# A change to a kernel

A Trainium2 kernel in raw Bass. Each change is traced through the code before it is run; then its result is given, and at the end why.

## The inputs

From the reference program:

~~~python
kernel_name = 'mk_vit_tower_d1_tok_img1024_r4_00c221'
~~~

The reference program's inputs, by name, type and shape:

~~~text
x: float32 [64, 3, 84, 84]
L0_tok_pixel_masks: float32 [4, 1, 168, 168]
L0_tok_conv_w: float32 [256, 3, 14, 14]
L0_tok_class_emb: float32 [256]
L0_tok_la_ln_q_g: float32 [256]
L0_tok_la_ln_q_b: float32 [256]
L0_tok_la_wq: float32 [256, 256]
L0_tok_la_ln_kv_g: float32 [256]
L0_tok_la_ln_kv_b: float32 [256]
L0_tok_la_wkv: float32 [256, 512]
L0_tok_la_proj_w: float32 [256, 256]
L0_tok_la_proj_b: float32 [256]
L0_tok_ga_ln_q_g: float32 [256]
L0_tok_ga_ln_q_b: float32 [256]
L0_tok_ga_wq: float32 [256, 256]
L0_tok_ga_ln_kv_g: float32 [256]
L0_tok_ga_ln_kv_b: float32 [256]
L0_tok_ga_wkv: float32 [256, 512]
L0_tok_ga_proj_w: float32 [256, 256]
L0_tok_ga_proj_b: float32 [256]
L0_tok_mod_w: float32 [256, 256]
L0_tok_mod_b: float32 [256]
L0_attn_Wq: float32 [2, 256, 256]
L0_attn_Wk: float32 [2, 256, 256]
L0_attn_Wv: float32 [2, 256, 256]
L0_attn_Wb: float32 [2, 256, 8]
L0_attn_Wo: float32 [2, 256, 256]
L0_attn_onorm_w: float32 [2, 32]
L0_attn_norm1_w: float32 [2, 256]
L0_attn_norm2_w: float32 [2, 256]
L0_attn_Wg: float32 [2, 256, 1408]
L0_attn_Wd: float32 [2, 704, 256]
L0_attn_final_norm_w: float32 [256]
L0_ffn_w_gate: float32 [704, 256]
L0_ffn_w_up: float32 [704, 256]
L0_ffn_w_down: float32 [256, 704]
~~~

## The kernel

This version passes the check below. Parts that the changes do not touch are left out, as marked.

~~~python
from contextlib import ExitStack
import concourse.bass as bass
from concourse import mybir
ALU = mybir.AluOpType
ACT = mybir.ActivationFunctionType
AX = mybir.AxisListType
F32 = mybir.dt.float32
I32 = mybir.dt.int32
P = 128
C = 256
CH = C // P
H = 8
DH = C // H
HP = P // DH
IMGS = 64
SLOTS = 5
NT = IMGS * SLOTS
NW = 4 * IMGS
NP_ = 9
HD = 5
KC, KP = 5, 120
GRP = 3 * P
LAYERS = 2
INTER = 704
FC = 6
HALVES = 2
NG = 20
PJ = 5
NB = NG // 2
EPS_LN, EPS_RMS = 1e-5, 1e-6
SCALE = C ** -0.5
(V_CLS, V_LQG, V_LQB, V_LKG, V_LKB, V_LPB, V_GQG, V_GQB, V_GKG, V_GKB, V_GPB, V_MB, V_N1, V_N2, V_FW,
 V_ON) = (0, 2, 4, 6, 8, 10, 12, 14, 16, 18, 20, 22, 24, 28, 32, 34)
NVEC = 36
T_KV, T_Q, T_PR, T_GQ, T_GKV, T_GP, T_MOD = 0, 1024, 1536, 2048, 2560, 3584, 4096
NTW = 4608
L_Q, L_K, L_VB, L_B, L_O, L_G, L_D = 0, 512, 1024, 1552, 1568, 2080, 4896
NLW = 6432
K_ID, K_BLK, K_AP, K_IC, K_LV, K_L0T = 0, 128, 256, 384, 416, 576
NK = 608
X_BANK, H_BANK = (4, 5, 0), (4, 0, 2)
LEVELS = 5
NBW = INTER // 16
ROUND_HALF = 1.5 * 2 ** 22
TIE_DOWN = 1.0 - 2.0 ** -22
def build(nc, xp, cw_d, vec_d, wt_d, wl_d, wf_d, cst_d, out):
    ctx = ExitStack()
    with ctx:
        def sb(name, shape, dt=F32):
            return ctx.enter_context(nc.sbuf_tensor(name, shape, dt))
# ... lines 51 to 89 left out
        xT = sb("xT", [P, CH, NT])
# ... lines 91 to 94 left out
        sg = cwb[:, 1280:1920].rearrange("p (j n) -> p j n", j=CH)
        rs = cwb[:, 1920:1920 + NT]
        xg = big[0:KP, :].rearrange("p (g k n) -> p g k n", g=6, k=KC)
        apm = big[:, 0:NG * P].rearrange("p (g n) -> p g n", g=NG)
# ... lines 99 to 107 left out
        oT = big[:, 10240:10880].rearrange("p (j n) -> p j n", j=CH)
# ... lines 109 to 112 left out
        bt = pf[:, 3840:4480].rearrange("p (j n) -> p j n", j=CH)
        sf = wf[:, :]
        kh = sf[:, 0:640].rearrange("p (j n) -> p j n", j=CH)
        kbq = sf[:, 640:1920].rearrange("p (a j n) -> p a j n", a=2, j=CH)
        act = sf[:, 1920:3840].rearrange("p (i n) -> p i n", i=FC)
        vf = wt[:, :]
        vs = vf[:, 0:640].rearrange("p (g n) -> p g n", g=NG)
        tb = vf[:, 640:660]
        bv = vf[:, 704:1344].rearrange("p (g n) -> p g n", g=NG)
        tc_ = vf[:, 1344:1984].rearrange("p (g n) -> p g n", g=NG)
        yc = vf[:, 1984:2624].rearrange("p (g n) -> p g n", g=NG)
        uc = vf[:, 2624:3264].rearrange("p (g n) -> p g n", g=NG)
        osb = vf[:, 3264:3904].rearrange("p (g n) -> p g n", g=NG)
        osq = vf[:, 3904:4544].rearrange("p (g n) -> p g n", g=NG)
        oss = sb("oss", [P, NG])
        h1 = sb("h1", [P, 3, C])
        xn = pf[:, 0:3 * C].rearrange("p (t n) -> p t n", t=3)
        stt = sb("stt", [P, 3, 6])
        mv = sb("mv", [P, 3, 2])
        rs3 = sb("rs3", [P, 3])
        xqT = pf[:, 3 * C:3 * C + CH * NT].rearrange("p (c n) -> p c n", c=CH)
        hh = big[:, 0:3 * INTER].rearrange("p (t n) -> p t n", t=3)
        sgu = big[:, 3 * INTER:4 * INTER]
        hqT = big[:, 3072:3072 + FC * NT].rearrange("p (i n) -> p i n", i=FC)
        qa = sb("qa", [P, 2, 48 * 16])
        qs = sb("qs", [P, 3, 48])
        ps = ctx.enter_context(nc.psum_tensor("ps", [P, 8, 512], F32))
        def bank32(b, r):
            return ps[r, b, 0:NT].rearrange("p (g n) -> p g n", n=32)
        def half(x, q, b):
            return x[32 * q:32 * q + 32, NB * b:NB * (b + 1), :].rearrange("p g n -> p (g n)")
        ident = cst[:, K_ID:K_ID + P]
        blk = cst[:, K_BLK:K_BLK + P]
# ... lines 146 to 149 left out
        def tw(at):
            return wt[:, at:at + 512].rearrange("p (c n) -> p c n", c=CH)
        def lw(at, n=C, c=CH):
            return wl[:, at:at + c * n].rearrange("p (c n) -> p c n", c=c)
        wvb = wl[:, L_VB:L_VB + 528].rearrange("p (c j n) -> p c j n", c=CH, j=2)
        wb = lw(L_B, H)
        wg = lw(L_G, 2 * INTER)
        wd = lw(L_D, C, FC)
        once = """sqsum vprod_low cw vecs consts tokw ffnw cwc wkvg ones conv copied squared xsum red_mm red mean_mm centered
            csq var_mm rstd lnq q_mm q kv_mm k_used v_kept stat_mm rk score softmax attn vprod agg aggr_t aggT
            proj_mm loc kvb_mm kvb cls_mm cls_c cls_v cls_n gq_mm u ga_mean ga_c ga_sq ga_var ga_rs ga_n ga_s ga_max
            ga_e ga_sum ga_gv ga_agg ga_proj h0 mod_mm x_mean x_c x_sq x_var x_rs wq wq_t wqT
            zeros fin_sq fin_ms fin_rs fin_y h1_t h1 stats rs3 xn xq xq_t xqT gu_mm gate hh hq hq_t hqT
            out_mm outs stored"""
        EACH = {
            "lwa": 16, "lwb": 16, "x": 4, "n_sq": 2, "n_ms": 2, "n_rs": 4, "h": 4, "k_mm": 1, "q2_mm": 1, "bt_mm": 1,
            "v_mm": 1, "silu": 10, "ss_mm": 2, "rkq": 4, "kq": 5, "wbx": 1, "ap_mm": 3, "ap": 3, "y_mm": 2 * (LEVELS - 1), "pairs": 8, "y": 2 * (LEVELS - 1),
            "z_mm": 2 * (LEVELS - 1), "tp": 2 * (LEVELS - 1), "t": 0, "u1_mm": 2, "u1": 2, "u1_two": 2, "r_mm": 2, "b2": 4, "u2_mm": 2, "u2": 2, "u2_two": 2,
            "o_mm": 2, "osq": 2, "oss": 2, "ors": 2, "on": 1, "o_t": 1, "oT": 3, "wo_mm": 2, "up_mm": FC, "sg": FC,
            "act": FC, "dn_mm": 2,
        }
        S = {n: ctx.enter_context(nc.semaphore("s_" + n)) for n in (*once.split(), *EACH)}
        s_x = [ctx.enter_context(nc.semaphore(f"s_patches{g}")) for g in range(6)]
        s_dq = ctx.enter_context(nc.semaphore("s_quant_step"))
        blk_ = ctx.enter_context(nc.Block())
        def load_layer(sp, l, what):
            if what == 0:
                sp.dma_start(wl[:, 0:L_G], wl_d[l, :, 0:L_G]).then_inc(S["lwa"], 16)
            else:
                sp.dma_start(wl[:, L_G:NLW], wl_d[l, :, L_G:NLW]).then_inc(S["lwb"], 16)
        @blk_.sync
        def _(sp):
# ... lines 182 to 193 left out
            for l in range(1, LAYERS):
                sp.wait_ge(S["wo_mm"], EACH["wo_mm"] * (l - 1) + 2)
                load_layer(sp, l, 0)
                sp.wait_ge(S["dn_mm"], EACH["dn_mm"] * (l - 1) + 2)
# ... lines 198 to 205 left out
        def _(pool):
# ... lines 207 to 209 left out
            for g in range(6):
                pool.wait_ge(s_x[g], 16)
                hf = g // 3
                for a in range(3):
# ... lines 214 to 217 left out
                    if n and not (g % 3 == 0 and a == 1):
                        pool.wait_ge(S["xsum"], n)
                    nc.gpsimd.tensor_tensor(xs[:, hf], old, new, ALU.add).then_inc(S["xsum"], 1)
                    n += 1
            for g in range(6):
# ... lines 223 to 236 left out
            pool.wait_ge(S["wq_t"], 9)
            nc.gpsimd.memset(act[0:64, FC - 1, :], 0.0).then_inc(S["zeros"], 1)
            for l in range(LAYERS):
                pool.wait_ge(S["lwa"], EACH["lwa"] * l + 16)
                if l:
                    pool.wait_ge(S["bt_mm"], l)
                nc.gpsimd.tensor_copy(wbx[:, :, :, :].rearrange("p c h d -> p (c h) d"),
                                      wb.rearrange("p c h -> p (c h)").unsqueeze(2).broadcast_to([P, CH * H, DH])
                                      ).then_inc(S["wbx"], 1)
        def rsqrt(act_, out_, in_, sem, eps, scale=1.0, k=None, layer=None):
            nc.scalar.activation(out_, in_, ACT.Ln, bias=eps, scale=scale).then_inc(S[sem], 1)
            act_.wait_ge(S[sem], k if layer is None else EACH[sem] * layer + k)
            nc.scalar.activation(out_, out_, ACT.Exp, scale=-0.5).then_inc(S[sem], 1)
        @blk_.scalar
        def _(act_):
            nc.scalar.preload_act_table_set("natural_log_exp_and_others")
            def copy_group(g):
                for c in range(CH):
                    i = 2 * g + c
                    act_.wait_ge(S["conv"], i + 1)
                    nc.scalar.copy(pecT[:, c, g * GRP:(g + 1) * GRP], ps[:, i % 4, 0:GRP]).then_inc(S["copied"], 1)
            def square_group(g):
                if g == 3:
                    act_.wait_ge(S["stat_mm"], 1)
                for c in range(CH):
                    act_.wait_ge(S["copied"], 2 * g + c + 1)
                    nc.scalar.activation(sq[:, c, g % 3 * GRP:(g % 3 + 1) * GRP], pecT[:, c, g * GRP:(g + 1) * GRP],
                                         ACT.Square).then_inc(S["squared"], 1)
            copy_group(0)
            square_group(0)
            act_.wait_ge(S["cls_c"], 1)
            nc.scalar.activation(clsv[:, 2:4], clsv[:, 0:2], ACT.Square).then_inc(S["cls_v"], 1)
            copy_group(1)
            square_group(1)
# ... lines 271 to 278 left out
            def red_sq(hf):
                if hf:
                    act_.wait_ge(S["var_mm"], hf)
                act_.wait_ge(S["centered"], hf + 1)
                nc.scalar.activation(redq[:, :, :], redc[:, :, :], ACT.Square).then_inc(S["csq"], 1)
            def red_rs(hf):
                act_.wait_ge(S["var_mm"], hf + 1)
                if hf:
                    act_.wait_ge(S["lnq"], 4 * hf)
                rsqrt(act_, rsr[:, :], ps[:, 5, 128:256], "rstd", EPS_LN, k=2 * hf + 1)
            def q_copy(hf):
                act_.wait_ge(S["q_mm"], hf + 1)
                nc.scalar.copy(q_sb[:, hf, :], ps[:, 5, 256:512]).then_inc(S["q"], 1)
            def rk_half(hf):
                act_.wait_ge(S["stat_mm"], hf + 1)
                rsqrt(act_, rk[:, hf, :], ps[:, 7 - hf, 0:NP_], "rk", EPS_LN, k=2 * hf + 1)
            def keep_v(un):
                hf, uu = divmod(un, 5)
                n = min(2, NP_ - 2 * uu)
                act_.wait_ge(S["kv_mm"], un + 1)
                nc.scalar.copy(v_sb[:, hf, 2 * uu:2 * uu + n, :],
                               ps[:, 2 + un % 2, 0:n * C].rearrange("p (n c) -> p n c", n=n)
                               ).then_inc(S["v_kept"], 1)
# ... lines 302 to 333 left out
            act_.wait_ge(S["softmax"], 3)
            nc.scalar.activation(sc[:, 0], sc[:, 0], ACT.Exp, scale=SCALE).then_inc(S["score"], 1)
            for un in range(5, 10):
                keep_v(un)
            act_.wait_ge(S["softmax"], 8)
            nc.scalar.activation(sc[:, 1], sc[:, 1], ACT.Exp, scale=SCALE).then_inc(S["score"], 1)
            act_.wait_ge(S["ga_c"], 1)
            nc.scalar.activation(lga2[:, :, :], lga[:, :, :], ACT.Square).then_inc(S["ga_sq"], 1)
            act_.wait_ge(S["ga_var"], 1)
            rsqrt(act_, rsg, ps[:, 1, 0:NW], "ga_rs", EPS_LN, k=1)
            act_.wait_ge(S["ga_max"], 2)
            nc.scalar.activation(ge[:, :, :, :], ge[:, :, :, :], ACT.Exp, scale=SCALE).then_inc(S["ga_e"], 1)
            weights_out(0, 6)
            act_.wait_ge(S["x_c"], 1)
            nc.scalar.activation(sqx[:, :, :], xT[:, :, :], ACT.Square).then_inc(S["x_sq"], 1)
            weights_out(6, 9)
            act_.wait_ge(S["x_var"], 1)
            rsqrt(act_, rs[:, :], ps[:, 1, 0:NT], "x_rs", EPS_LN, k=1)
            def norm(l, half):
                act_.wait_ge(S["x"], EACH["x"] * l + 2 + 2 * half)
                nc.scalar.activation(sqx[:, :, :], xT[:, :, :], ACT.Square).then_inc(S["n_sq"], 1)
                act_.wait_ge(S["n_ms"], EACH["n_ms"] * l + half + 1)
                rsqrt(act_, rs[:, :], ps[:, 0, 0:NT], "n_rs", EPS_RMS, k=2 * half + 1, layer=l)
            def layer(l):
# ... lines 358 to 363 left out
                for a in range(2):
                    act_.wait_ge(S["silu"], EACH["silu"] * l + a + 1)
                    nc.scalar.activation(kqsq[:, a], skq[:, a], ACT.Square).then_inc(S["silu"], 1)
                act_.wait_ge(S["bt_mm"], EACH["bt_mm"] * l + 1)
                nc.scalar.activation(bt[:, :, :], ps[:, 5:7, 0:NT], ACT.Tanh, scale=0.5).then_inc(S["silu"], 1)
                act_.wait_ge(S["v_mm"], EACH["v_mm"] * l + 1)
                for pj0, n, src in ((0, 2, ps[:, 7, 0:264]), (2, 2, ps[:, 0, 0:264]), (4, 1, ps[:, 7, 264:396])):
# ... lines 371 to 382 left out
                for lev in range(1, LEVELS):
                    for b in range(2):
                        act_.wait_ge(S["y_mm"], EACH["y_mm"] * l + 2 * (lev - 1) + b + 1)
                        if lev > 1:
                            act_.wait_ge(S["z_mm"], EACH["z_mm"] * l + 2 * (lev - 2) + b + 1)
                        nc.scalar.copy(yc[:, NB * b:NB * (b + 1), :], bank32(4 + b, slice(0, P))).then_inc(S["y"], 1)
                for b in range(2):
                    act_.wait_ge(S["u1_mm"], EACH["u1_mm"] * l + b + 1)
                    nc.scalar.copy(half(uc, 0, b), ps[0:32, 4 + b, 0:NT]).then_inc(S["u1"], 1)
                for b in range(2):
                    act_.wait_ge(S["u2_mm"], EACH["u2_mm"] * l + b + 1)
                    nc.scalar.copy(half(uc, 1, b), ps[32:64, 4 + b, 0:NT]).then_inc(S["u2"], 1)
                for b in range(2):
                    act_.wait_ge(S["o_mm"], EACH["o_mm"] * l + b + 1)
                    nc.scalar.activation(osq[:, NB * b:NB * (b + 1), :].rearrange("p g n -> p (g n)"),
                                         ps[:, 6 + b, 0:NT], ACT.Square).then_inc(S["osq"], 1)
                act_.wait_ge(S["oss"], EACH["oss"] * l + 2)
                rsqrt(act_, oss[:, :], oss[:, :], "ors", EPS_RMS, scale=1.0 / DH, k=1, layer=l)
                norm(l, 1)
                nc.scalar.preload_act_table_set("silu_and_others")
                for i in range(FC):
                    act_.wait_ge(S["up_mm"], EACH["up_mm"] * l + i + 1)
                    if i >= 2:
                        act_.wait_ge(S["act"], EACH["act"] * l + i - 1)
                    if i < FC - 1:
                        nc.scalar.activation(sg[:, i % 2, :], ps[:, i % 3, 0:NT], ACT.Silu).then_inc(S["sg"], 1)
                    else:
                        nc.scalar.activation(sg[64:P, i % 2, :], ps[0:64, i % 3, 0:NT], ACT.Silu).then_inc(S["sg"], 1)
            for l in range(LAYERS):
                layer(l)
                nc.scalar.preload_act_table_set("natural_log_exp_and_others")
            act_.wait_ge(S["x"], EACH["x"] * LAYERS + 2)
            nc.scalar.activation(sqx[:, :, :], xT[:, :, :], ACT.Square).then_inc(S["fin_sq"], 1)
            act_.wait_ge(S["fin_ms"], 1)
            rsqrt(act_, rs[:, :], ps[:, 0, 0:NT], "fin_rs", EPS_RMS, k=1)
# ... lines 418 to 424 left out
            def x_across(p):
                n = P if p < 2 else 64
                act_.wait_ge(S["xq_t"], p + 1)
                nc.scalar.copy(xqT[:, :, P * p:P * p + n],
                               ps[:, X_BANK[p], 0:2 * n].rearrange("p (c n) -> p c n", c=2)).then_inc(S["xqT"], 1)
            def gate(p):
                n = P if p < 2 else 64
                act_.wait_ge(S["gu_mm"], p + 1)
                if p:
                    act_.wait_ge(S["hh"], p)
                b = 4 * (p % 2)
                nc.scalar.activation(sgu[0:n, :].rearrange("p (a n) -> p a n", a=2), ps[0:n, b:b + 2, 0:352],
                                     ACT.Silu).then_inc(S["gate"], 1)
            def h_across(p):
                n = P if p < 2 else 64
                b = H_BANK[p]
                act_.wait_ge(S["hq_t"], p + 1)
                nc.scalar.copy(hqT[:, 0:4, P * p:P * p + n],
                               ps[:, b, 0:4 * n].rearrange("p (k n) -> p k n", k=4)).then_inc(S["hqT"], 1)
                nc.scalar.copy(hqT[:, 4, P * p:P * p + n], ps[:, b + 1, 0:n]).then_inc(S["hqT"], 1)
                nc.scalar.copy(hqT[0:64, 5, P * p:P * p + n], ps[0:64, b + 1, n:2 * n]).then_inc(S["hqT"], 1)
# ... lines 446 to 455 left out
        def _(dve):
            v = nc.vector
            steps = [0]
            def step(ins):
                steps[0] += 1
                ins.then_inc(s_dq, 1)
                dve.wait_ge(s_dq, steps[0])
            def quant_scale(src, k=0):
                p, nb = src.shape[0], src.shape[1] // 16
                am, scl, ri = (qs[0:p, 3 * k + i, 0:nb] for i in range(3))
                step(v.tensor_reduce(am, src.rearrange("p (b n) -> p b n", n=16), AX.X, ALU.max,
                                     apply_absolute_value=True))
                step(v.tensor_scalar(scl, am, 1.0 / 6.0, 1e-12, ALU.mult, ALU.max))
                step(v.reciprocal(ri, scl))
                step(v.tensor_scalar(ri, ri, TIE_DOWN, None, ALU.mult))
            def quant_step(src, k=0):
                p, nb = src.shape[0], src.shape[1] // 16
                r, m = (qa[0:p, 2 * k + i, 0:16 * nb] for i in range(2))
                step(v.tensor_tensor(r.rearrange("p (b n) -> p b n", n=16), src.rearrange("p (b n) -> p b n", n=16),
                                     qs[0:p, 3 * k + 2, 0:nb].unsqueeze(2).broadcast_to([p, nb, 16]), ALU.mult))
                step(v.tensor_scalar(m.bitcast(I32), r.bitcast(I32), 0x7F800000, None, ALU.bitwise_and))
                step(v.tensor_scalar(m, m, 1.0, ROUND_HALF, ALU.max, ALU.mult))
            def quant_round(src, done, k=0):
                p, nb = src.shape[0], src.shape[1] // 16
                r, m = (qa[0:p, 2 * k + i, 0:16 * nb] for i in range(2))
                step(v.tensor_tensor(r, r, m, ALU.add))
                step(v.tensor_tensor(r, r, m, ALU.subtract))
                v.tensor_tensor(src.rearrange("p (b n) -> p b n", n=16), r.rearrange("p (b n) -> p b n", n=16),
                                qs[0:p, 3 * k + 1, 0:nb].unsqueeze(2).broadcast_to([p, nb, 16]), ALU.mult
                                ).then_inc(S[done], 1)
                dve.wait_ge(S[done], quantized.setdefault(done, 0) + 1)
                quantized[done] += 1
            def quantize(src, done):
                quant_scale(src)
                quant_step(src)
                quant_round(src, done)
            def weights(piece, part):
                src = wf[:, piece * INTER:(piece + 1) * INTER]
                if part == 0:
                    if piece == 0:
                        dve.wait_ge(S["ffnw"], 16)
                    quant_scale(src)
                elif part == 1:
                    quant_step(src)
                else:
                    quant_round(src, "wq")
            quantized = {}
            dve.wait_ge(S["cw"], 16)
            v.tensor_reduce(cmean[:, :], cw[:, :, :], AX.X, ALU.add).then_inc(S["cwc"], 1)
            dve.wait_ge(S["cwc"], 1)
            v.tensor_scalar(cmean[:, :], cmean[:, :], 1.0 / C, None, ALU.mult).then_inc(S["cwc"], 1)
            dve.wait_ge(S["cwc"], 2)
            v.tensor_tensor(cwc[:, :, :], cw[:, :, :], cmean[:, :].unsqueeze(2).broadcast_to([KP, KC, C]),
# ... lines 509 to 522 left out
            dve.wait_ge(S["cls_n"], 2)
            v.tensor_tensor(clsv[:, 6:8], clsv[:, 6:8], vec[:, V_GQB:V_GQB + 2], ALU.add).then_inc(S["cls_n"], 1)
            for piece in range(1):
                for part in range(3):
# ... lines 527 to 533 left out
            def red_a(hf):
                cols = slice(hf * P, (hf + 1) * P)
                dve.wait_ge(S["red_mm"], hf + 1)
                v.tensor_scalar(redT[:, :, cols], ps[:, 4, 0:C].rearrange("p (c n) -> p c n", c=2), 1.0 / NP_, None,
                                ALU.mult).then_inc(S["red"], 1)
            def red_b(hf):
                cols = slice(hf * P, (hf + 1) * P)
                dve.wait_ge(S["mean_mm"], hf + 1)
                dve.wait_ge(S["red"], hf + 1)
                v.tensor_tensor(redc[:, :, :], redT[:, :, cols],
                                ps[:, 5, 0:P].unsqueeze(1).broadcast_to([P, CH, P]), ALU.subtract
                                ).then_inc(S["centered"], 1)
            def red_c(hf):
                dve.wait_ge(S["rstd"], 2 * hf + 2)
                dve.wait_ge(S["centered"], hf + 1)
                if hf:
                    dve.wait_ge(S["q_mm"], hf)
                for c in range(CH):
                    v.scalar_tensor_tensor(lnq[:, c, :], redc[:, c, :], vec[:, V_LQG + c:V_LQG + c + 1], rsr[:, :],
                                           ALU.mult, ALU.mult).then_inc(S["lnq"], 1)
                dve.wait_ge(S["lnq"], 4 * hf + 2)
                for c in range(CH):
                    v.tensor_scalar(lnq[:, c, :], lnq[:, c, :], vec[:, V_LQB + c:V_LQB + c + 1], None,
                                    ALU.add).then_inc(S["lnq"], 1)
            ku = [0]
            def k_signal(ins):
                ku[0] += 1
                ins.then_inc(S["k_used"], 1)
            def scores_bias(hf):
                dve.wait_ge(S["q"], hf + 1)
                dve.wait_ge(S["kvb"], 1)
                if ku[0]:
                    dve.wait_ge(S["k_used"], ku[0])
                else:
                    dve.wait_ge(S["u"], 3)
                k_signal(v.tensor_tensor(prod[:, 0, :], q_sb[:, hf, :], kvb[:, 0:C], ALU.mult))
                dve.wait_ge(S["k_used"], ku[0])
                k_signal(v.tensor_reduce(qkb[:, hf, :], prod[:, 0, :].rearrange("p (h d) -> p h d", h=H), AX.X,
                                         ALU.add))
            def scores(un):
                hf, uu = divmod(un, 5)
                n = min(2, NP_ - 2 * uu)
                dve.wait_ge(S["kv_mm"], un + 1)
                dve.wait_ge(S["k_used"], ku[0])
                v.tensor_tensor(prod[:, 0:n, :], ps[:, un % 2, 0:n * C].rearrange("p (n c) -> p n c", n=n),
                                q_sb[:, hf, :].unsqueeze(1).broadcast_to([P, n, C]), ALU.mult
                                ).then_inc(S["k_used"], 1)
                ku[0] += 1
                dve.wait_ge(S["k_used"], ku[0])
                k_signal(v.tensor_reduce(sc[:, hf, 2 * uu:2 * uu + n, :].rearrange("p n h -> p (n h)"),
                                         prod[:, 0:n, :].rearrange("p n (h d) -> p (n h) d", h=H), AX.X, ALU.add))
            def softmax_a(hf):
                def nh(x):
                    return x.unsqueeze(1).broadcast_to([P, NP_, H])
# ... lines 588 to 600 left out
                def nh(x):
                    return x.unsqueeze(1).broadcast_to([P, NP_, H])
# ... lines 603 to 630 left out
            def local(hf):
                dve.wait_ge(S["aggr_t"], hf + 1)
                if hf:
                    dve.wait_ge(S["proj_mm"], hf)
                v.tensor_copy(aggT[:, :, :], ps[:, 4, 0:C].rearrange("p (c n) -> p c n", c=2)).then_inc(S["aggT"], 1)
                dve.wait_ge(S["proj_mm"], hf + 1)
                cols = slice(hf * P, (hf + 1) * P)
                for c in range(CH):
                    v.scalar_tensor_tensor(locT[:, c, cols], ps[:, 5, c * P:(c + 1) * P],
                                           vec[:, V_LPB + c:V_LPB + c + 1], redT[:, c, cols], ALU.add, ALU.add
                                           ).then_inc(S["loc"], 1)
# ... lines 642 to 697 left out
            for c in range(CH):
                v.tensor_scalar(lga[:, c, :], lga[:, c, :], vec[:, V_GKB + c:V_GKB + c + 1], None,
                                ALU.add).then_inc(S["ga_n"], 1)
            gs = ps[:, 2, :].rearrange("p (j w t) -> p j w t", j=CH, w=4)
            gvp = ps[:, 3, :].rearrange("p (j w t) -> p j w t", j=CH, w=4)
            dve.wait_ge(S["ga_s"], 1)
            v.tensor_reduce(gmx[:, :, :], gs.rearrange("p j w t -> p j t w"), AX.X, ALU.max).then_inc(S["ga_max"], 1)
            dve.wait_ge(S["ga_max"], 1)
            v.tensor_tensor(ge[:, :, :, :], gs, gmx[:, :, :].unsqueeze(2).broadcast_to([P, CH, 4, IMGS]),
                            ALU.subtract).then_inc(S["ga_max"], 1)
            dve.wait_ge(S["mod_mm"], 1)
            for j in range(CH):
                v.tensor_scalar(hT0[:, j, 0:NW], ps[:, 6, j * NW:(j + 1) * NW], vec[:, V_MB + j:V_MB + j + 1], None,
                                ALU.add).then_inc(S["h0"], 1)
            dve.wait_ge(S["ga_e"], 1)
            v.tensor_reduce(gsum[:, :, :], ge[:, :, :, :].rearrange("p j w t -> p j t w"), AX.X, ALU.add
# ... lines 714 to 726 left out
            for j in range(CH):
                v.tensor_scalar(hT0[:, j, NW:NT], ps[:, 7, j * IMGS:(j + 1) * IMGS], vec[:, V_CLS + j:V_CLS + j + 1],
                                vec[:, V_GPB + j:V_GPB + j + 1], ALU.add, ALU.add).then_inc(S["h0"], 1)
            dve.wait_ge(S["x_mean"], 1)
            dve.wait_ge(S["h0"], 4)
# ... lines 732 to 735 left out
            for c in range(CH):
                v.tensor_tensor(xT[:, c, :], xT[:, c, :], rs[:, :], ALU.mult).then_inc(S["x"], 1)
            def normed(l, half, at):
                dve.wait_ge(S["n_rs"], EACH["n_rs"] * l + 2 * half + 2)
                dve.wait_ge(S["x"], EACH["x"] * l + 2 + 2 * half)
                for c in range(CH):
                    w = vec[:, at + 2 * l + c:at + 2 * l + c + 1]
                    v.scalar_tensor_tensor(hT[:, c, :], xT[:, c, :], w, rs[:, :], ALU.mult, ALU.mult
                                           ).then_inc(S["h"], 1)
            def layer(l):
                normed(l, 0, V_N1)
                dve.wait_ge(S["silu"], EACH["silu"] * l + 10)
                v.scalar_tensor_tensor(bv[:, :, :], tb.unsqueeze(2).broadcast_to([P, NG, DH]), 1.0, vs[:, :, :],
                                       ALU.add, ALU.mult).then_inc(S["kq"], 1)
                dve.wait_ge(S["rkq"], EACH["rkq"] * l + 2)
                v.tensor_tensor(kh[:, :, :], skq[:, 0], rkq[:, 0], ALU.mult).then_inc(S["kq"], 1)
# ... lines 752 to 755 left out
                v.tensor_tensor(kbq[:, 1], skq[:, 1], rkq[:, 1], ALU.mult).then_inc(S["kq"], 1)
                v.tensor_copy(ttc[:, :, :], ic.unsqueeze(1).broadcast_to([P, NG, 32])).then_inc(S["kq"], 1)
                def pairs(b):
                    g = slice(NB * b, NB * (b + 1))
                    m = cst[:, K_L0T:K_L0T + 32].bitcast(I32)
                    dve.wait_ge(S["ap"], EACH["ap"] * l + 2 + b)
                    for q in range(4):
                        r = slice(32 * q, 32 * q + 32)
                        v.copy_predicated(ttc[r, g, :], m[r, :].unsqueeze(1).broadcast_to([32, NB, 32]),
                                          apm[r, g, 32 * (q % 2):32 * (q % 2) + 32]).then_inc(S["pairs"], 1)
                    dve.wait_ge(S["pairs"], EACH["pairs"] * l + 4 * b + 4)
                    v.transpose(tc_[:, g, :].rearrange("p g n -> p (g n)"),
                                ttc[:, g, :].rearrange("p g n -> p (g n)")).then_inc(S["t"], 1)
# ... lines 769 to 779 left out
                for lev in range(1, LEVELS):
                    m = cst[:, K_LV + 32 * lev:K_LV + 32 * lev + 32].bitcast(I32)
                    for b in range(2):
                        g = slice(NB * b, NB * (b + 1))
                        dve.wait_ge(S["z_mm"], EACH["z_mm"] * l + 2 * (lev - 1) + b + 1)
                        v.copy_predicated(tc_[:, g, :], m.unsqueeze(1).broadcast_to([P, NB, 32]),
                                          bank32(6 + b, slice(0, P))).then_inc(S["tp"], 1)
                        dve.wait_ge(S["tp"], EACH["tp"] * l + 2 * (lev - 1) + b + 1)
                        v.transpose(ttc[:, g, :].rearrange("p g n -> p (g n)"),
                                    tc_[:, g, :].rearrange("p g n -> p (g n)")).then_inc(S["t"], 1)
                for b in range(2):
                    dve.wait_ge(S["u1_mm"], EACH["u1_mm"] * l + b + 1)
                    v.tensor_copy(half(uc, 2, b), ps[64:96, 4 + b, 0:NT]).then_inc(S["u1_two"], 1)
                for b in range(2):
                    dve.wait_ge(S["r_mm"], EACH["r_mm"] * l + b + 1)
                    for a in range(2):
                        q = 2 * a + 1
                        v.tensor_tensor(half(bv, q, b), half(bv, q, b), ps[32 * q:32 * q + 32, 6 + b, 0:NT], ALU.add
                                        ).then_inc(S["b2"], 1)
                for b in range(2):
                    dve.wait_ge(S["u2_mm"], EACH["u2_mm"] * l + b + 1)
                    v.tensor_copy(half(uc, 3, b), ps[96:128, 4 + b, 0:NT]).then_inc(S["u2_two"], 1)
                for b in range(2):
                    dve.wait_ge(S["osq"], EACH["osq"] * l + b + 1)
                    g = slice(NB * b, NB * (b + 1))
                    v.tensor_reduce(oss[:, g], osq[:, g, :], AX.X, ALU.add).then_inc(S["oss"], 1)
                dve.wait_ge(S["ors"], EACH["ors"] * l + 2)
                v.tensor_tensor(osb[:, :, :].rearrange("p (a g) n -> p a g n", a=2),
                                ps[:, 6:8, 0:NT].rearrange("p a (g n) -> p a g n", n=32),
                                oss[:, :].rearrange("p (a g) -> p a g", a=2).unsqueeze(3).broadcast_to([P, 2, NB, DH]),
                                ALU.mult).then_inc(S["on"], 1)
                dve.wait_ge(S["o_t"], EACH["o_t"] * l + 1)
                onw = vec[:, V_ON + l:V_ON + l + 1]
                for p in range(3):
                    src = (ps[:, 2 * 0 + 1, :].rearrange("p (s j n) -> p s j n", s=2, j=2)[:, p] if p < 2 else
                           ps[:, 2, 0:P].rearrange("p (j n) -> p j n", j=2))
                    v.tensor_scalar(oT[:, :, P * p:min(P * p + P, NT)], src, onw, None, ALU.mult
                                    ).then_inc(S["oT"], 1)
                for j in range(CH):
                    dve.wait_ge(S["wo_mm"], EACH["wo_mm"] * l + j + 1)
                    v.tensor_tensor(xT[:, j, :], xT[:, j, :], ps[:, 3 + j, 0:NT], ALU.add).then_inc(S["x"], 1)
                normed(l, 1, V_N2)
                for i in range(FC):
                    dve.wait_ge(S["sg"], EACH["sg"] * l + i + 1)
                    r = slice(0, P) if i < FC - 1 else slice(64, P)
                    b = 3 + i % 3 if i < FC - 1 else i % 3
                    v.tensor_tensor(act[r, i, :], sg[r, i % 2, :], ps[r, b, 0:NT], ALU.mult).then_inc(S["act"], 1)
                for j in range(CH):
                    dve.wait_ge(S["dn_mm"], EACH["dn_mm"] * l + j + 1)
                    v.tensor_tensor(xT[:, j, :], xT[:, j, :], ps[:, 6 + j, 0:NT], ALU.add).then_inc(S["x"], 1)
            for l in range(LAYERS):
                layer(l)
            dve.wait_ge(S["fin_rs"], 2)
# ... lines 833 to 836 left out
            dve.wait_ge(S["fin_y"], 2)
            v.tensor_tensor(hT0[:, :, :], hT0[:, :, :], xT[:, :, :], ALU.add).then_inc(S["fin_y"], 1)
            dve.wait_ge(S["h1"], 2)
            for p in range(3):
# ... lines 841 to 867 left out
        def _(pe):
            mm = nc.tensor.matmul
            def norm_sum(out_, src, weights):
                for c in range(CH):
                    last = mm(out_, weights, src[:, c], start=(c == 0), stop=(c == CH - 1))
                return last
            def conv(g):
                pe.wait_ge(s_x[g], 16)
                for c in range(CH):
                    i = 2 * g + c
                    if i >= 4:
                        pe.wait_ge(S["copied"], i - 3)
                    for k in range(KC):
                        last = mm(ps[:, i % 4, 0:GRP], cwc[:, k, c * P:(c + 1) * P], xg[:, g, k, :],
                                  start=(k == 0), stop=(k == KC - 1))
                    last.then_inc(S["conv"], 1)
            def red(hf):
                pe.wait_ge(S["xsum"], 8 * hf + 8)
                if hf:
                    pe.wait_ge(S["red"], hf)
                for c in range(CH):
                    for k in range(KC):
                        last = mm(ps[:, 4, c * P:(c + 1) * P], cw[:, k, c * P:(c + 1) * P], xs[:, hf, k, :],
                                  start=(k == 0), stop=(k == KC - 1))
                last.then_inc(S["red_mm"], 1)
            def red_mean(hf):
                pe.wait_ge(S["red"], hf + 1)
                if hf:
                    pe.wait_ge(S["q"], hf)
                norm_sum(ps[:, 5, 0:P], redT[:, :, hf * P:(hf + 1) * P], ones[:, :]).then_inc(S["mean_mm"], 1)
            def red_var(hf):
                pe.wait_ge(S["csq"], hf + 1)
                norm_sum(ps[:, 5, P:2 * P], redq[:, :, :], ones[:, :]).then_inc(S["var_mm"], 1)
            def query(hf):
                pe.wait_ge(S["lnq"], 4 * hf + 4)
                for c in range(CH):
                    last = mm(ps[:, 5, C:2 * C], lnq[:, c, :], tw(T_Q)[:, c, :], start=(c == 0), stop=(c == CH - 1))
                last.then_inc(S["q_mm"], 1)
            def stat(hf):
                pe.wait_ge(S["sqsum"], 3 * hf + 3)
                for t in range(NP_):
                    last = mm(ps[:, 7 - hf, t:t + 1], sq[:, 0, t * P:(t + 1) * P], ones[:, 0:1],
                              start=True, stop=True)
                last.then_inc(S["stat_mm"], 1)
# ... lines 912 to 924 left out
            K_AT = [2 + 2 * (un + 1) + (4 if un >= 5 else 0) for un in range(10)]
# ... lines 926 to 928 left out
            pe.wait_ge(S["vecs"], 16)
            norm_sum(ps[:, 7, 0:1], vec[:, V_CLS:V_CLS + 2].unsqueeze(2), ones[:, :]).then_inc(S["cls_mm"], 1)
            conv(1)
            pe.wait_ge(S["cls_v"], 1)
            norm_sum(ps[:, 7, 8:9], clsv[:, 2:4].unsqueeze(2), ones[:, :]).then_inc(S["cls_mm"], 1)
            pe.wait_ge(S["tokw"], 16)
            for c in range(CH):
# ... lines 936 to 969 left out
            def to_channels(hf):
                pe.wait_ge(S["agg"], 3 * hf + 3)
                if hf:
                    pe.wait_ge(S["aggT"], hf)
                else:
                    pe.wait_ge(S["red"], 2)
                for c in range(CH):
                    last = nc.tensor.transpose(ps[:, 4, c * P:(c + 1) * P], agg[:, c * P:(c + 1) * P], ident)
                last.then_inc(S["aggr_t"], 1)
            def project(hf):
                pe.wait_ge(S["aggT"], hf + 1)
                if hf:
                    pe.wait_ge(S["loc"], 2 * hf)
                else:
                    pe.wait_ge(S["q"], 2)
                for j in range(CH):
                    for c in range(CH):
                        last = mm(ps[:, 5, j * P:(j + 1) * P], tw(T_PR)[:, c, j * P:(j + 1) * P], aggT[:, c, :],
                                  start=(c == 0), stop=(c == CH - 1))
                last.then_inc(S["proj_mm"], 1)
# ... lines 990 to 1054 left out
            def norm(l, half):
                pe.wait_ge(S["n_sq"], EACH["n_sq"] * l + half + 1)
                norm_sum(ps[:, 0, 0:NT], sqx[:, :, :], ones[:, :]).then_inc(S["n_ms"], 1)
            def keep_clock(bank, n):
                for _ in range(n):
                    mm(ps[:, bank, 0:NT], ones[:, :], cst[:, 0:NT], start=True, stop=True)
            def project_to(bank, w, j):
                for c in range(CH):
                    last = mm(ps[:, bank, 0:NT], w(c, j), hT[:, c, :], start=(c == 0), stop=(c == CH - 1))
                return last
            def layer(l):
# ... lines 1066 to 1133 left out
                def solve(rows, b):
                    for g in range(NB * b, NB * (b + 1)):
                        for q in rows:
                            r = slice(32 * q, 32 * q + 32)
                            last = mm(ps[r, 4 + b, 32 * (g % NB):32 * (g % NB) + 32], ttc[r, g, :],
                                      bv[r, g, :], start=True, stop=True)
                    return last
# ... lines 1141 to 1144 left out
                for b in range(2):
                    pe.wait_ge(S["u1"], EACH["u1"] * l + b + 1)
                    pe.wait_ge(S["u1_two"], EACH["u1_two"] * l + b + 1)
                    for g in range(NB * b, NB * (b + 1)):
                        for a in range(2):
                            last = mm(ps[64 * a + 32:64 * a + 64, 6 + b, 32 * (g % NB):32 * (g % NB) + 32],
                                      apm[64 * a:64 * a + 32, g, 32:64], uc[64 * a:64 * a + 32, g, :],
                                      start=True, stop=True)
                    last.then_inc(S["r_mm"], 1)
                for b in range(2):
                    pe.wait_ge(S["b2"], EACH["b2"] * l + 2 * b + 2)
                    solve((1, 3), b).then_inc(S["u2_mm"], 1)
                for b in range(2):
                    pe.wait_ge(S["u2"], EACH["u2"] * l + b + 1)
                    pe.wait_ge(S["u2_two"], EACH["u2_two"] * l + b + 1)
                    if b == 0:
                        pe.wait_ge(S["b2"], EACH["b2"] * (l + 1))
                    for g in range(NB * b, NB * (b + 1)):
                        for a in range(2):
                            r = slice(64 * a, 64 * a + 64)
                            last = mm(ps[r, 6 + b, 32 * (g % NB):32 * (g % NB) + 32], apm[r, g, 64:P], uc[r, g, :],
                                      start=True, stop=True)
                    last.then_inc(S["o_mm"], 1)
                keep_clock(5, 5)
                pe.wait_ge(S["on"], EACH["on"] * l + 1)
                for pj in range(PJ):
                    o_ = ps[:, 1, P * pj:P * pj + P] if pj < 4 else ps[:, 2, 0:P]
                    last = nc.tensor.transpose(o_, osb[:, 4 * pj:4 * pj + 4, :].rearrange("p g n -> p (g n)"), ident)
                last.then_inc(S["o_t"], 1)
                keep_clock(5, 2)
                pe.wait_ge(S["oT"], EACH["oT"] * l + 3)
                for j in range(CH):
                    for c in range(CH):
                        last = mm(ps[:, 3 + j, 0:NT], lw(L_O)[:, c, j * P:(j + 1) * P], oT[:, c, :],
                                  start=(c == 0), stop=(c == CH - 1))
                    last.then_inc(S["wo_mm"], 1)
                keep_clock(5, 2)
                norm(l, 1)
                keep_clock(5, 4)
                pe.wait_ge(S["lwb"], 16 * l + 16)
                pe.wait_ge(S["h"], EACH["h"] * l + 4)
                pe.wait_ge(S["n_rs"], EACH["n_rs"] * l + 3)
                for i in range(FC):
                    if i >= 3:
                        pe.wait_ge(S["act"], EACH["act"] * l + i - 2)
                    if i < FC - 1:
                        project_to(i % 3, lambda c, j: wg[:, c, i * P:(i + 1) * P], 0)
                        last = project_to(3 + i % 3, lambda c, j: wg[:, c, 640 + i * P:640 + (i + 1) * P], 0)
                    else:
                        last = project_to(i % 3, lambda c, j: wg[:, c, 1280:1408], 0)
                    last.then_inc(S["up_mm"], 1)
                pe.wait_ge(S["on"], EACH["on"] * l + 1)
                pe.wait_ge(S["zeros"], 2)
                for j in range(CH):
                    for i in range(FC):
                        if j == 0:
                            pe.wait_ge(S["act"], EACH["act"] * l + i + 1)
                        last = mm(ps[:, 6 + j, 0:NT], wd[:, i, j * P:(j + 1) * P], act[:, i, :],
                                  start=(i == 0), stop=(i == FC - 1))
                    last.then_inc(S["dn_mm"], 1)
            for l in range(LAYERS):
                layer(l)
            pe.wait_ge(S["fin_sq"], 1)
            norm_sum(ps[:, 0, 0:NT], sqx[:, :, :], ones[:, :]).then_inc(S["fin_ms"], 1)
# ... lines 1209 to 1235 left out
            for p in range(3):
                n = P if p < 2 else 64
                pe.wait_ge(S["hq"], p + 1)
                pe.wait_ge(S["hh"], min(p + 2, 3))
                for k in range(FC):
                    w = min(P, INTER - k * P)
# ... lines 1242 to 1269 left out
def kernel(**inputs):
# ... lines 1271 to 1273 left out
    def a(name):
        return np.asarray(inputs[name])
    def rows(w, chunks):
        return w.reshape(chunks, P, -1).transpose(1, 0, 2).reshape(P, -1)
# ... lines 1278 to 1284 left out
    def vector(w):
        return w.reshape(CH, P).T
# ... lines 1287 to 1292 left out
    cols += [np.tile(a("L0_attn_onorm_w")[l], HP)[:, None] for l in range(LAYERS)]
# ... lines 1294 to 1310 left out
    for name, arr in arrays.items():
        arrays[name] = np.ascontiguousarray(arr)
        args.append(nc.dram_tensor(name, arr.shape, F32, kind="ExternalInput").ap())
    out = nc.dram_tensor("out", (IMGS, SLOTS, C), F32, kind="ExternalOutput").ap()
# ... lines 1315 to 1318 left out
~~~

## The check

Each version is built for the chip and then run in the instruction-level simulator with its race detector on. The run must end, and the outputs must be finite and agree with the reference within bounds. A version can fail by a data race, a semaphore race, a deadlock, NaN or inf, wrong values, a read of memory that it has not written, or a refusal by the build. The simulator fills memory that was never written with NaN and refuses most reads of bytes that still belong to an earlier tile.

## Change 1, to the kernel above

~~~diff
--- before.py
+++ after.py
@@ -122,9 +122,8 @@
         tc_ = vf[:, 1344:1984].rearrange("p (g n) -> p g n", g=NG)
         yc = vf[:, 1984:2624].rearrange("p (g n) -> p g n", g=NG)
         uc = vf[:, 2624:3264].rearrange("p (g n) -> p g n", g=NG)
-        osb = vf[:, 3264:3904].rearrange("p (g n) -> p g n", g=NG)
-        osq = vf[:, 3904:4544].rearrange("p (g n) -> p g n", g=NG)
-        oss = sb("oss", [P, NG])
+        ro = vf[:, 3264:3904].rearrange("p (j n) -> p j n", j=CH)
+        osq = vf[:, 3904:4544].rearrange("p (j n) -> p j n", j=CH)
         h1 = sb("h1", [P, 3, C])
         xn = pf[:, 0:3 * C].rearrange("p (t n) -> p t n", t=3)
         stt = sb("stt", [P, 3, 6])
@@ -165,7 +164,7 @@
             "lwa": 16, "lwb": 16, "x": 4, "n_sq": 2, "n_ms": 2, "n_rs": 4, "h": 4, "k_mm": 1, "q2_mm": 1, "bt_mm": 1,
             "v_mm": 1, "silu": 10, "ss_mm": 2, "rkq": 4, "kq": 5, "wbx": 1, "ap_mm": 3, "ap": 3, "y_mm": 2 * (LEVELS - 1), "pairs": 8, "y": 2 * (LEVELS - 1),
             "z_mm": 2 * (LEVELS - 1), "tp": 2 * (LEVELS - 1), "t": 0, "u1_mm": 2, "u1": 2, "u1_two": 2, "r_mm": 2, "b2": 4, "u2_mm": 2, "u2": 2, "u2_two": 2,
-            "o_mm": 2, "osq": 2, "oss": 2, "ors": 2, "on": 1, "o_t": 1, "oT": 3, "wo_mm": 2, "up_mm": FC, "sg": FC,
+            "o_first": 1, "o_mm": 2, "osq": 2, "oss_mm": 2, "ors": 4, "oT": 2, "wo_mm": 2, "up_mm": FC, "sg": FC,
             "act": FC, "dn_mm": 2,
         }
         S = {n: ctx.enter_context(nc.semaphore("s_" + n)) for n in (*once.split(), *EACH)}
@@ -392,12 +391,12 @@
                 for b in range(2):
                     act_.wait_ge(S["u2_mm"], EACH["u2_mm"] * l + b + 1)
                     nc.scalar.copy(half(uc, 1, b), ps[32:64, 4 + b, 0:NT]).then_inc(S["u2"], 1)
-                for b in range(2):
-                    act_.wait_ge(S["o_mm"], EACH["o_mm"] * l + b + 1)
-                    nc.scalar.activation(osq[:, NB * b:NB * (b + 1), :].rearrange("p g n -> p (g n)"),
-                                         ps[:, 6 + b, 0:NT], ACT.Square).then_inc(S["osq"], 1)
-                act_.wait_ge(S["oss"], EACH["oss"] * l + 2)
-                rsqrt(act_, oss[:, :], oss[:, :], "ors", EPS_RMS, scale=1.0 / DH, k=1, layer=l)
+                for j in range(CH):
+                    act_.wait_ge(S["o_mm"], EACH["o_mm"] * l + j + 1)
+                    nc.scalar.activation(osq[:, j, :], ps[:, 6 + j, 0:NT], ACT.Square).then_inc(S["osq"], 1)
+                for j in range(CH):
+                    act_.wait_ge(S["oss_mm"], EACH["oss_mm"] * l + j + 1)
+                    rsqrt(act_, ro[:, j, :], ps[:, 4 + j, 0:NT], "ors", EPS_RMS, scale=1.0 / DH, k=2 * j + 1, layer=l)
                 norm(l, 1)
                 nc.scalar.preload_act_table_set("silu_and_others")
                 for i in range(FC):
@@ -799,25 +798,14 @@
                 for b in range(2):
                     dve.wait_ge(S["u2_mm"], EACH["u2_mm"] * l + b + 1)
                     v.tensor_copy(half(uc, 3, b), ps[96:128, 4 + b, 0:NT]).then_inc(S["u2_two"], 1)
-                for b in range(2):
-                    dve.wait_ge(S["osq"], EACH["osq"] * l + b + 1)
-                    g = slice(NB * b, NB * (b + 1))
-                    v.tensor_reduce(oss[:, g], osq[:, g, :], AX.X, ALU.add).then_inc(S["oss"], 1)
-                dve.wait_ge(S["ors"], EACH["ors"] * l + 2)
-                v.tensor_tensor(osb[:, :, :].rearrange("p (a g) n -> p a g n", a=2),
-                                ps[:, 6:8, 0:NT].rearrange("p a (g n) -> p a g n", n=32),
-                                oss[:, :].rearrange("p (a g) -> p a g", a=2).unsqueeze(3).broadcast_to([P, 2, NB, DH]),
-                                ALU.mult).then_inc(S["on"], 1)
-                dve.wait_ge(S["o_t"], EACH["o_t"] * l + 1)
                 onw = vec[:, V_ON + l:V_ON + l + 1]
-                for p in range(3):
-                    src = (ps[:, 2 * 0 + 1, :].rearrange("p (s j n) -> p s j n", s=2, j=2)[:, p] if p < 2 else
-                           ps[:, 2, 0:P].rearrange("p (j n) -> p j n", j=2))
-                    v.tensor_scalar(oT[:, :, P * p:min(P * p + P, NT)], src, onw, None, ALU.mult
-                                    ).then_inc(S["oT"], 1)
+                for j in range(CH):
+                    dve.wait_ge(S["ors"], EACH["ors"] * l + 2 * j + 2)
+                    v.scalar_tensor_tensor(oT[:, j, :], ps[:, 6 + j, 0:NT], onw, ro[:, j, :], ALU.mult, ALU.mult
+                                           ).then_inc(S["oT"], 1)
                 for j in range(CH):
                     dve.wait_ge(S["wo_mm"], EACH["wo_mm"] * l + j + 1)
-                    v.tensor_tensor(xT[:, j, :], xT[:, j, :], ps[:, 3 + j, 0:NT], ALU.add).then_inc(S["x"], 1)
+                    v.tensor_tensor(xT[:, j, :], xT[:, j, :], ps[:, 2 + j, 0:NT], ALU.add).then_inc(S["x"], 1)
                 normed(l, 1, V_N2)
                 for i in range(FC):
                     dve.wait_ge(S["sg"], EACH["sg"] * l + i + 1)
@@ -1154,30 +1142,36 @@
                 for b in range(2):
                     pe.wait_ge(S["b2"], EACH["b2"] * l + 2 * b + 2)
                     solve((1, 3), b).then_inc(S["u2_mm"], 1)
+                def outputs(a, gs, j):
+                    r = slice(64 * a, 64 * a + 64)
+                    for g in gs:
+                        pj, h = divmod(g, HP)
+                        slot, head = (2 * (pj // 2) + a, pj % 2) if pj < 4 else (4, a)
+                        if head == j:
+                            last = mm(ps[DH * h:DH * h + DH, 6 + j, IMGS * slot:IMGS * slot + IMGS], uc[r, g, :],
+                                      apm[r, g, 64:P], start=True, stop=True)
+                    return last
+                pe.wait_ge(S["b2"], EACH["b2"] * (l + 1))
                 for b in range(2):
                     pe.wait_ge(S["u2"], EACH["u2"] * l + b + 1)
-                    pe.wait_ge(S["u2_two"], EACH["u2_two"] * l + b + 1)
-                    if b == 0:
-                        pe.wait_ge(S["b2"], EACH["b2"] * (l + 1))
-                    for g in range(NB * b, NB * (b + 1)):
-                        for a in range(2):
-                            r = slice(64 * a, 64 * a + 64)
-                            last = mm(ps[r, 6 + b, 32 * (g % NB):32 * (g % NB) + 32], apm[r, g, 64:P], uc[r, g, :],
-                                      start=True, stop=True)
-                    last.then_inc(S["o_mm"], 1)
-                keep_clock(5, 5)
-                pe.wait_ge(S["on"], EACH["on"] * l + 1)
-                for pj in range(PJ):
-                    o_ = ps[:, 1, P * pj:P * pj + P] if pj < 4 else ps[:, 2, 0:P]
-                    last = nc.tensor.transpose(o_, osb[:, 4 * pj:4 * pj + 4, :].rearrange("p g n -> p (g n)"), ident)
-                last.then_inc(S["o_t"], 1)
-                keep_clock(5, 2)
-                pe.wait_ge(S["oT"], EACH["oT"] * l + 3)
+                    for j in range(CH):
+                        last = outputs(0, range(NB * b, NB * (b + 1)), j)
+                last.then_inc(S["o_first"], 1)
+                pe.wait_ge(S["u2_two"], EACH["u2_two"] * l + 2)
+                pe.wait_ge(S["o_first"], l + 1)
                 for j in range(CH):
-                    for c in range(CH):
-                        last = mm(ps[:, 3 + j, 0:NT], lw(L_O)[:, c, j * P:(j + 1) * P], oT[:, c, :],
+                    outputs(1, range(NG), j).then_inc(S["o_mm"], 1)
+                for j in range(CH):
+                    pe.wait_ge(S["osq"], EACH["osq"] * l + j + 1)
+                    mm(ps[:, 4 + j, 0:NT], blk, osq[:, j, :], start=True, stop=True).then_inc(S["oss_mm"], 1)
+                keep_clock(1, 3)
+                for c in range(CH):
+                    pe.wait_ge(S["oT"], EACH["oT"] * l + c + 1)
+                    for j in range(CH):
+                        last = mm(ps[:, 2 + j, 0:NT], lw(L_O)[:, c, j * P:(j + 1) * P], oT[:, c, :],
                                   start=(c == 0), stop=(c == CH - 1))
-                    last.then_inc(S["wo_mm"], 1)
+                        if c:
+                            last.then_inc(S["wo_mm"], 1)
                 keep_clock(5, 2)
                 norm(l, 1)
                 keep_clock(5, 4)
@@ -1193,7 +1187,7 @@
                     else:
                         last = project_to(i % 3, lambda c, j: wg[:, c, 1280:1408], 0)
                     last.then_inc(S["up_mm"], 1)
-                pe.wait_ge(S["on"], EACH["on"] * l + 1)
+                pe.wait_ge(S["oT"], EACH["oT"] * l + 2)
                 pe.wait_ge(S["zeros"], 2)
                 for j in range(CH):
                     for i in range(FC):
~~~

### Trace

1. The hunks, in order.
- Views: `osb` and `oss` go. `ro` takes `vf[:, 3264:3904]` as [P,2,320], and `osq` keeps `vf[:, 3904:4544]` with shape [P,2,320].
- `EACH`: `oss`, `on`, `o_t` go. `o_first` 1 and `oss_mm` 2 come, `ors` goes 2 to 4, `oT` 3 to 2.
- ACT: `osq` is squared per j from bank 6+j. `rsqrt` reads bank 4+j into `ro[:, j, :]`.
- DVE: the reduce, the scaling and the three-part copy go. One `scalar_tensor_tensor` per j reads bank 6+j and `ro`. The residual add reads bank 2+j.
- PE: `outputs` writes banks 6 and 7 transposed, `o_first` splits a=0 from a=1, `blk` sums go to banks 4 and 5, `keep_clock(1, 3)` is new, and output projection goes to banks 2 and 3 with c outermost.
- PE: the wait before the down projection becomes `oT` at 2l+2.

2. Operand roles. The old call had lhsT = `apm[r, g, 64:P]` and rhs = `uc[r, g, :]`, giving [image, d]. The new call has lhsT = `uc[r, g, :]` (K=64, M=32) and rhs = `apm[r, g, 64:P]` (N=64), giving [d, image]. The output is `ps[32h:32h+32, 6+j, 64*slot:64*slot+64]`, whose shape [32,64] agrees. Rows start at 0 or 64 and output partitions at 0, 32, 64 or 96. The Trainium skill's TensorE page puts tile positions at those 32-aligned starts, taken from the operands. No rule there forbids a 64-row by 32-column tile, and the row and column groups are separate masks.

3. Does the new placement equal the old `oT`? Formerly pj = 2s+jj filled `oT[:, jj, 128s + 64a + img]` on partition 32h+d, and pj=4 filled chunk a at columns 256 to 319. Now g=0, a=0: pj=0, h=0, slot 0, head 0. g=9, a=1: pj=2, h=1, slot 2*1+1=3, head 0, so columns 192 to 255; the old place was 128+64=192, chunk 0. g=19: pj=4, h=3, slot 4, head a, columns 256 to 319. These agree.

4. Is every byte of banks 6 and 7 in columns 0:320 written? For j=0: a=0 gives slots 0 (pj 0), 2 (pj 2), 4 (pj 4), and a=1 gives slots 1 and 3. For j=1: a=0 gives 0 and 2, and a=1 gives 1, 3 and 4. Each has h = 0..3. All five slots and four quadrants are filled, once each. `last` is also always bound: b=0, j=1 finds pj=1, and b=1, j=1 finds pj=3.

5. Row tiles meeting in one bank and quadrant. The a=0 products use rows 0:64 and the a=1 products use rows 64:128, and both reach all quadrants of banks 6 and 7. The PSUM page warns that two row tiles of one tiling mode writing one bank × quadrant collide. The code puts `last.then_inc(S["o_first"], 1)` on the final a=0 product (g=15, j=1) and `pe.wait_ge(S["o_first"], l + 1)` before the first a=1 product. Matmuls start and complete in program order by the TensorE page, so that increment covers all earlier a=0 products. The value is 1 in layer 0 and 2 in layer 1, which suits.

6. Earlier occupants of banks 6 and 7. `r_mm` wrote quadrants 1 and 3 from row tiles 0:32 and 64:96, and DVE read them with increments of `b2`. `pe.wait_ge(S["b2"], EACH["b2"] * (l + 1))` demands all four before the first output product. Could that wait, moved ahead of `u2`, deadlock? DVE's `b2` adds need only `r_mm`, issued before, and PE has already waited for 2b+2 = 4 ahead of the second `solve`. It closes.

7. Inputs of the products. For a=0 rows 0:32 of `uc` come from `u1` and 32:64 from `u2`, both waited per b. For a=1 rows 64:96 come from `u1_two` (waited before `r_mm`) and rows 96:128 from `u2_two`, waited at 2l+2. The left-out producers of `apm` serve the old products with the same operands.

8. Squares and sums. `o_mm` reaches 2l+1 when bank 6 is complete, while PE may be writing bank 7; ACT reads only bank 6. `mm(ps[:, 4 + j, 0:NT], blk, osq[:, j, :], ...)` follows `osq` at 2l+j+1. Are banks 4 and 5 free? Their last readers are ACT's `u2` copies and DVE's `u2_two` copies, both waited to 2l+2. Their last writers from other row tiles, `u2_mm`, completed before those copies. Closed.

9. Value of `blk`. Its constants are left out. The old mean was a sum over 32 d times 1/DH. The new scale is still `1.0 / DH`, so `blk` has to hold plain ones in 32×32 blocks. The name and per-head `rkq` stage fit that, but no printed line fixes the value. Partition layout 32h+d makes each block exactly one head.

10. `ors` counts. In layer 0: Ln 1, wait 1, Exp 2, Ln 3, wait 3, Exp 4. Layer 1 adds 4. The `k=2 * j + 1` waits match. DVE waits 4l+2, then 4l+4. `osq` for both j needs no `oss_mm`, and both `oss_mm` need no `oT`, so no cycle arises.

11. DVE's `scalar_tensor_tensor`: PSUM input, [P,1] scalar `onw`, SBUF `ro`; one PSUM tensor, all starting at partition 0. Bank 6+j is complete through ACT's `o_mm` wait ahead of `ors`. ACT's square of bank 6+j is complete because `oss_mm` waited on `osq`. While DVE reads bank 6, ACT reads bank 5. Bank clash absent.

12. Reuse of `ro`. It replaces `osb`, in the token weights' space. ACT writes it only after `oss_mm`, behind the front end's PE work and after the layer's many waits. In layer 1, DVE's reads from layer 0 precede its `x` increments, on which ACT's `norm` waits. `osq` is reread only by PE, ahead of the later `o_mm`. Closed.

13. `keep_clock(1, 3)` writes bank 1 with no wait on `on`. By then PE holds `osq` 2l+2 and `u2_two` 2l+2, so ACT and DVE are past every earlier access in their layer's order; the accesses left before the projection are to banks 4 to 7. `keep_clock(5, 2)` overwrites the sums in bank 5 only after `oT` 2l+2, which follows ACT's read by `ors` 4l+4.

14. Projection in banks 2 and 3. With c outermost, each bank has one group: start at c=0, stop at c=1. The interleaved groups are in different banks, so neither `first_mm` clears the other's bits. `wo_mm` rises only for c=1, j=0 and 1, making 2 per layer; DVE and the sync engine wait on those values. The residual add reads bank 2 while PE writes bank 3. The FFN products into banks 2 and 3 wait for `h` 4l+4, after both adds.

15. Down projection. Banks 6 and 7 were last read by the two `oT` instructions; `pe.wait_ge(S["oT"], EACH["oT"] * l + 2)` covers them. No printed line keeps a removed name.

16. Weighing. No fault follows from the printed code. The riskiest access is the a=1 product into quadrants already written by a=0; the `o_first` wait closes it. What remains open is the content of `blk` and acceptance of the 64×32 tile. The forecast is a pass.

Verdict before the run: it passes the check (chance of passing: 88 in 100).

### Result

The version passed the check. It also gave the right result on a Trainium2 chip.

## Why change 1 passed

A near version failed with a data race:

~~~text
PsumBankConflict: PSUM bank conflict (core 0): PE WRITE(ps) and the earlier PE WRITE(ps) both use PSUM bank 6, partitions 0-31, and nothing orders them: the earlier instruction is PE instruction #1096 and engine PE is only synchronized with PE instructions through #1075. PSUM collision: two Tensor Engine matmuls from different row tiles (stationary operands at SBUF partitions 0 and 64, tiling mode 64x32) write the same PSUM bank quadrant (partitions 0-31 and 0-31) without ordering. The PE array runs different row tiles of one tiling mode concurrently; on trn2 this is NRT error 1004 (PSUM_COLLISION) at 4 or more fp32 columns per matmul and silently wrong sums at 1-2 columns.
[cut]
~~~

From that version to this one:

~~~diff
--- before.py
+++ after.py
@@ -165,5 +165,5 @@
             "v_mm": 1, "silu": 10, "ss_mm": 2, "rkq": 4, "kq": 5, "wbx": 1, "ap_mm": 3, "ap": 3, "y_mm": 2 * (LEVELS - 1), "pairs": 8, "y": 2 * (LEVELS - 1),
             "z_mm": 2 * (LEVELS - 1), "tp": 2 * (LEVELS - 1), "t": 0, "u1_mm": 2, "u1": 2, "u1_two": 2, "r_mm": 2, "b2": 4, "u2_mm": 2, "u2": 2, "u2_two": 2,
-            "o_mm": 2, "osq": 2, "oss_mm": 2, "ors": 4, "oT": 2, "wo_mm": 2, "up_mm": FC, "sg": FC,
+            "o_first": 1, "o_mm": 2, "osq": 2, "oss_mm": 2, "ors": 4, "oT": 2, "wo_mm": 2, "up_mm": FC, "sg": FC,
             "act": FC, "dn_mm": 2,
         }
@@ -1143,20 +1143,23 @@
                     pe.wait_ge(S["b2"], EACH["b2"] * l + 2 * b + 2)
                     solve((1, 3), b).then_inc(S["u2_mm"], 1)
+                def outputs(a, gs, j):
+                    r = slice(64 * a, 64 * a + 64)
+                    for g in gs:
+                        pj, h = divmod(g, HP)
+                        slot, head = (2 * (pj // 2) + a, pj % 2) if pj < 4 else (4, a)
+                        if head == j:
+                            last = mm(ps[DH * h:DH * h + DH, 6 + j, IMGS * slot:IMGS * slot + IMGS], uc[r, g, :],
+                                      apm[r, g, 64:P], start=True, stop=True)
+                    return last
+                pe.wait_ge(S["b2"], EACH["b2"] * (l + 1))
                 for b in range(2):
                     pe.wait_ge(S["u2"], EACH["u2"] * l + b + 1)
-                    pe.wait_ge(S["u2_two"], EACH["u2_two"] * l + b + 1)
-                    if b == 0:
-                        pe.wait_ge(S["b2"], EACH["b2"] * (l + 1))
                     for j in range(CH):
-                        for g in range(NB * b, NB * (b + 1)):
-                            pj, h = divmod(g, HP)
-                            for a in range(2):
-                                slot, head = (2 * (pj // 2) + a, pj % 2) if pj < 4 else (4, a)
-                                if head == j:
-                                    r = slice(64 * a, 64 * a + 64)
-                                    last = mm(ps[DH * h:DH * h + DH, 6 + j, IMGS * slot:IMGS * slot + IMGS],
-                                              uc[r, g, :], apm[r, g, 64:P], start=True, stop=True)
-                        if b:
-                            last.then_inc(S["o_mm"], 1)
+                        last = outputs(0, range(NB * b, NB * (b + 1)), j)
+                last.then_inc(S["o_first"], 1)
+                pe.wait_ge(S["u2_two"], EACH["u2_two"] * l + 2)
+                pe.wait_ge(S["o_first"], l + 1)
+                for j in range(CH):
+                    outputs(1, range(NG), j).then_inc(S["o_mm"], 1)
                 for j in range(CH):
                     pe.wait_ge(S["osq"], EACH["osq"] * l + j + 1)
~~~

The danger is in banks 6 and 7. The kernel before the change wrote `ps[r, 6 + b, ...]` from the same rows `r`, so row tiles 0:64 and 64:128 reached different quadrants. The new target `ps[DH * h:DH * h + DH, 6 + j, ...]` depends on the head, so both row tiles reach all four quadrants.

The near version alternated `a` inside the `g` loop. At g=0, a=0 and a=1 both write bank 6, partitions 0-31, in slots 0 and 1, with no wait between. The message names that bank, that quadrant, and stationary operands at partitions 0 and 64 in mode 64x32; g=0 is a likely instance, as the message gives no loop index.

The passing version issues all a=0 products first. It increments `o_first` on the last (g=15, bank 7) and runs `pe.wait_ge(S["o_first"], l + 1)` before any a=1 product. The deciding rule, that different row tiles of one tiling mode may not write one bank and quadrant unordered, is in the message and in the Trainium skill's PSUM page. Matmuls complete in program order by the TensorE page, so one increment covers the whole first pass. In-order completion does not prevent two tiles from overlapping; the wait does. The chip run of the passing version gave the right result; the near version on a chip is not run.

The trace in hindsight. The forecast was right. Step 5 decided it: it named the two row tiles, all quadrants of banks 6 and 7, and the `o_first` wait, with values 1 and 2. Recounting the slots (20 groups, two `a`), the last a=0 product g=15, and the `ors` counts confirms them. Steps 9 and 12, and the bank 1 to 3 history in steps 13 and 14, rested partly on left-out lines. The result settles that `blk` serves as an unscaled per-head sum within the bounds and that the 64x32 tile is accepted.

To carry over. When a matmul's output partitions stop following its stationary rows, list which row tiles write each PSUM bank and quadrant, and require a completion wait or an explicit drain between different row tiles of one tiling mode, even though both are on the Tensor Engine queue.
